# A change to a kernel

A Trainium2 kernel in raw Bass. Each change is traced through the code before it is run; then its result is given, and at the end why.

## The inputs

From the reference program:

~~~python
kernel_name = 'mk_decoder_preln_d2_seqx_r8_fa7af5'
~~~

The reference program's inputs, by name, type and shape:

~~~text
x: float32 [32, 64, 512]
ctx_4096: float32 [32, 64, 512]
mask_1x1xSxS2_ff0: float32 [1, 1, 64, 64]
mask_SxS2_bk0: bool [64, 64]
L0_attn_q_weight: float32 [512, 512]
L0_attn_q_scale: float32 [512]
L0_attn_k_weight: float32 [128, 512]
L0_attn_k_scale: float32 [128]
L0_attn_v_weight: float32 [128, 512]
L0_attn_v_scale: float32 [128]
L0_attn_o_weight: float32 [512, 512]
L0_attn_o_scale: float32 [512]
L0_xattn_Wq: float32 [4096, 512]
L0_xattn_Wk: float32 [1024, 512]
L0_xattn_Wv: float32 [1024, 512]
L0_xattn_Wo: float32 [512, 4096]
L0_xattn_q_norm_w: float32 [128]
L0_xattn_k_norm_w: float32 [128]
L0_ffn_c1_w: float32 [16, 512]
L0_ffn_c2_w: float32 [1792, 16]
L0_ffn_w1: float32 [1792, 512]
L0_ffn_w2t: float32 [1792, 512]
L1_attn_Wqkv: float32 [512, 544]
L1_attn_Wo: float32 [512, 512]
L1_xattn_w_q: float32 [512, 512]
L1_xattn_w_k: float32 [128, 512]
L1_xattn_w_v: float32 [128, 512]
L1_xattn_w_out: float32 [512, 512]
L1_ffn_weight: float32 [512, 512]
L1_ffn_lora_A: float32 [8, 512, 16]
L1_ffn_lora_B: float32 [8, 16, 512]
L1_ffn_gw1: float32 [32, 512]
L1_ffn_gb1: float32 [32]
L1_ffn_ln_gamma: float32 [32]
L1_ffn_ln_beta: float32 [32]
L1_ffn_gw2: float32 [8, 32]
L1_ffn_gb2: float32 [8]
~~~

## The kernel

This version passes the check below. Parts that the changes do not touch are left out, as marked.

~~~python
from contextlib import ExitStack
import numpy as np
import concourse.bass as bass
from concourse import mybir
F32 = mybir.dt.float32
F32R = mybir.dt.float32r
U8 = mybir.dt.uint8
ALU = mybir.AluOpType
ACT = mybir.ActivationFunctionType
AX_X = mybir.AxisListType.X
P = 128
D = 512
# ... lines 13 to 18 left out
SEQ = 64
# ... lines 20 to 67 left out
class LayerNorm:
    FIRST = {name: n + 1 for n, name in enumerate(
        ("stat0", "aggr0", "stat1", "aggr1", "inv0", "stat2", "aggr2", "inv1", "stat3", "aggr3", "inv2", "inv3"))}
    def __init__(self, mem, X, ident, eps, wrap=0, width=STOK, xn=None, by_tile=False, groups=NST, kept=None, had=False,
                 small=None):
        self.X, self.ident, self.eps, self.wrap = X, ident, eps, wrap
        self.small = mem.sb("ln_small", [P, 10 * ST]) if small is None else small
# ... lines 75 to 79 left out
        self.xn = mem.sb("xn", [P, ST, D]) if xn is None else xn
        if kept is None:
# ... lines 82 to 85 left out
        first = by_tile or had
        self.stat = mem.sig("ln_stat", ST + ST + 1, groups, ST + ST + 1 if first else 0)
        self.sd_ready = mem.sig("ln_sd_ready", 1, groups, 1 if first else 0)
# ... lines 89 to 174 left out
def small_attention(nc, signals, kinds, X, consts, drams, prefix, early=None, out=None, lead=None):
    ident, eps, ones, headmask = consts["ident"], consts["eps"], consts["ones"], consts["headmask"]
    sign, pair = kinds == ("sign",), kinds == ("alibi", "cross")
    assert sign or pair
    NG = NST * len(kinds)
# ... lines 180 to 186 left out
    plan = attention_plan(NG, pair)
    SLOTS = len(plan)
    with ExitStack() as ctx:
# ... lines 190 to 218 left out
        if sign:
            scraw = mem.sb("scales_raw", [P, KC + 2])
            scp = mem.sb("scales_mean", [P, KC + 2])
            qs = mem.sb("q_scale", [P, KC])
            osc = mem.sb("o_scale", [P, D])
            sum_q = vT
            ysc = rv[:, :, :].rearrange("p k n -> p (k n)")
            unused = mem.sb("unused_root", [P, 1])
            sum_k = mem.sb("k_abs_sum", [P, P])
            sum_v = mem.sb("v_abs_sum", [P, P])
            sum_o = rk[:, :, :].rearrange("p k n -> p (k n)")
            early_of = [(early[0][:, k, st * STOK:(st + 1) * STOK], early[1][:, k, st * STOK:(st + 1) * STOK], raw[:, k, :])
                        for st, raw in ((0, rq), (1, ro)) for k in range(KC)]
            early_of += [(early[2][0][:, k, :], early[2][1][:, k, :], rq[:, k, :]) for k in range(KC)]
            EARLY = {2 * NP + n: n for n in range(3 * KC)}
        S = [mem.ps2(f"S{n}") for n in range(2)]
        G = [mem.ps(f"G{n}") for n in range(2)]
        TP = mem.ps("TP")
        O = mem.ps("O")
        n_small = 16 * (2 if sign else 4)
        small = mem.sig("small_landed", n_small, 1)
        w_landed = [mem.sig(f"weight_landed_{n}", 16, 1 if sign else 3, 16 if pair and n < 3 else 0) for n in range(4)]
        w_hi = mem.sig("weights_hi", 4 if sign else 27, 1, len(LEAD) if pair else 0)
        w_lo = mem.sig("weights_lo", 0 if sign else 25, 1, len(LEAD) if pair else 0)
        w_lo_v = mem.sig("weights_lo_by_vector", 0 if sign else 2, 1)
        w_abs = mem.sig("weights_abs", 4 if sign else 0, 1)
        w_sum = mem.sig("weights_summed", 2 if sign else 0, 1)
        pre_pe = mem.sig("prologue_pe", 2 if sign else 0, 1)
        if sign:
            x_first = mem.sig("x_landed_first", 16, 1)
            x_second = mem.sig("x_landed_second", 16, 1)
            x_rest = mem.sig("x_landed_rest", 16, 1)
            constants = mem.sig("constants_landed", 32, 1)
            e_landed = mem.sig("early_landed", 16 * 3, 1)
            e_hi, e_lo = mem.sig("early_hi", 3 * KC, 1), mem.sig("early_lo", 3 * KC, 1)
        PRE = 5 if sign else 2
        pre = mem.sig("prologue_vector", PRE, 1)
        pre_pool = mem.sig("prologue_pool", 7 if sign else 1, 1)
        def sig(name, per):
            return mem.sig(name, per, NG)
        k_done, kbd_ready = sig("k_product", 1), sig("kbd_ready", 1)
        q_done, q_ready = sig("q_product", KC), sig("q_ready", KC)
        vt_done, vt_ready = sig("vT_product", 1), sig("vT_ready", 1)
        v_done, v_ready = sig("v_turned", 1), sig("v_ready", 1)
        s_done = sig("scores", NP)
        s_read = sig("scores_read", 0 if sign else 2 * NP)
        summed = sig("vector_chain", NP)
        inv_ready = sig("inverse_sums", NP)
        norm_ready = sig("probabilities", 2 * NP)
        max_ready = sig("row_max_ready", 2 * NP)
        sub_ready = sig("shifted", 2 * NP)
        exp_ready = sig("exponentials", 2 * NP)
        t_done, pt_ready = sig("probs_turned", 2 * NP), sig("PT_ready", 2 * NP)
        pv_done = sig("values_product", NP)
        oh_ready, ol_ready = sig("oT_hi_ready", ST), sig("oT_lo_ready", ST)
        y_done = sig("y_product", ST)
        y_added = sig("y_added", ST * (2 if sign else 1))
        if pair:
            ctx_landed = mem.sig("ctx_landed", 32)
            cth_ready, ctl_ready = mem.sig("ctx_hi_ready", KC), mem.sig("ctx_lo_ready", KC)
        PK = lambda w: w[:, :, :]
        raws = [(rk, Wk), (rq, Wq), (rv, Wv), (ro, Wo)]
        if sign:
            pieces = {(0, name): (PK(raw), [PK(w[0])], n) for n, (name, (raw, w)) in enumerate(zip("kqvo", raws))}
            piece_order = [(0, name) for name in "kqvo"]
        else:
            columns = {name + str(c): (raws[n][0][:, :, c * P:(c + 1) * P],
                                       [w[:, :, c * P:(c + 1) * P] for w in raws[n][1]], n)
                       for n, name in ((1, "q"), (3, "o")) for c in range(KC)}
            whole = {name: (PK(raws[n][0]), [PK(w) for w in raws[n][1]], n) for n, name in ((0, "k"), (2, "v"), (3, "o"))}
            piece_order = [(0, name) for name in ("k", "q0", "q1", "q2", "q3", "v", "o0", "o1", "o2", "o3")]
            piece_order += [(1, name) for name in ("k", "q0", "v", "q1", "q2", "q3", "o0", "o1", "o2", "o3")]
            piece_order += [(2, name) for name in ("k", "q0", "v", "q1", "q2", "q3", "o")]
            pieces = {(g, name): {**columns, **whole}[name] for g, name in piece_order}
            pieces[2, "v"] = rv[:, :, 0:GW], [w[:, :, 0:GW] for w in Wv], 2
            pieces[2, "o"] = ro[:, 0, :], [w[:, 0, :] for w in Wo], 3
        PIECE = {item: n for n, item in enumerate(piece_order)}
        BY_VECTOR = [(1, "o0"), (1, "o1")]
        BY_POOL = [item for item in piece_order if item not in BY_VECTOR]
        def weight_slots(s):
            found = [(1, name) for at, name in ((NP * 2 + 3, "k"), (NP * 2 + 4, "q0"), (NP * 2 + 5, "v"), (NP * 2 + 7, "q1"),
                                                (NP * 3 + 1, "q2"), (NP * 3 + 2, "q3"), (NP * 4 + 5, "o0"), (NP * 4 + 5, "o1"),
                                                (NP * 4 + 5, "o2"), (NP * 4 + 5, "o3")) if at == s]
# ... lines 302 to 308 stand in the diff
            for part in plan[s]:
# ... lines 310 to 316 stand in the diff
        bank_no, had_by, last_in = {}, {}, {}
        for k, item in enumerate(order):
            n = sum(other in wide for other in order[:k]) % len(banks) if item in wide and pair else k % 2
            if n in last_in:
                had_by[item] = last_in[n]
            bank_no[item], last_in[n] = n, item
        bank_of = {item: banks[n] for item, n in bank_no.items()}
        def freed(item):
            i, name = item
            if i >= NG and name[0] != "x":
                return experts.freed(i - NG, name)
            if name == "o_scale":
                return pre, pre.at(0, 4)
            if name == "k":
                return kbd_ready, kbd_ready.at(i, 1)
            if name == "vt":
                return vt_ready, vt_ready.at(i, 1)
            if name == "vp":
                return v_ready, v_ready.at(i, 1)
            c = int(name[-1])
            if name[0] == "x":
                return ln.lo_ready, ln.lo_ready.at(i, c + 1)
            if name[0] == "q":
# ... lines 340 to 346 stand in the diff
            rows = [item for item in filled(s, 1) if item[1][0] == "x"]
# ... lines 348 to 353 stand in the diff
        def stats_slots(i):
            late = {NG + 1: {NP * 7 + 2: (0, 1), NP * 7 + 3: (2, 3)}, NG + 2: {NP * 7 + 7: (0, 1), NP * 8: (2, 3)},
                    NG + 3: {NP * 8 + 3: (0, 1), NP * 8 + 4: (2,), NP * 8 + 5: (3,)}}
            return late[i] if i > NG else {NP * (i - 2) + 3: (0, 1), NP * (i - 2) + 4: (2, 3)}
        def norm_slots(i):
            late = {NG + 1: {NP * 7 + 5: (0, 1), NP * 7 + 6: (2, 3)}, NG + 2: {NP * 8 + 2: (0, 1, 2, 3)},
                    NG + 3: {NP * 8 + 5: (0, 1, 2, 3)}}
            return late[i] if i > NG else {NP * (i - 2) + 6: (0, 1), NP * (i - 2) + 7: (2, 3)}
        def sd_slot(i):
            late = {NG + 1: NP * 7 + 4, NG + 2: NP * 8 + 1, NG + 3: None}
            return late[i] if i > NG else NP * (i - 2) + 5
        def stage_slots(i):
            return {NP * (i - 2) + 6: (0, 1), NP * (i - 2) + 8: (2, 3)}
        if pair:
            ln.other, ln.in_other = (cth, ctl), (NG + 1, NG + 3)
            experts = Experts(mem, X, consts, drams[2], out, ln, {
                "W": Wq, "A": Wk, "G": [w[:, :, 0:GW] for w in Wv], "B": [w[:, 0, :] for w in Wo],
                "landing": ro[:, 1:4, :].rearrange("p k n -> p (k n)"), "work": qT[:, 0, :, :].rearrange("p k n -> p (k n)"),
                "tmp": table[:, :, :, :, :].rearrange("p a b h s -> p (a b h s)").rearrange("p (i n) -> p i n", i=NST),
                "rows": craw, "spread": T[:, 0:NST, :, :].rearrange("p u h s -> p u (h s)"),
                "weighted": PT[:, :, :, :, :].rearrange("p u c g n -> p u (c g n)"),
                "hi": oh[:, :, :, :].rearrange("p t c n -> p t (c n)"), "lo": ol[:, :, :, :].rearrange("p t c n -> p t (c n)")})
        block = ctx.enter_context(nc.Block())
        @block.sync
        def _(eng):
            def load_weight(g, n):
                dst = pieces[2, "kqvo"[n]][0] if g == 2 and n != 1 else PK(raws[n][0])
                eng.dma_start(dst, drams[g]["kqvo"[n]]).then_inc(w_landed[n].sem, 16)
            def load_context(i, half):
                eng.dma_start(craw[:, :, :], drams[1]["ctxT"][:, 2 * half:2 * half + 2, (i % NST) * STOK:(i % NST + 1) * STOK])\
                   .then_inc(ctx_landed.sem, 16)
            if sign:
                for n in range(3):
                    load_weight(0, n)
                load_x(eng, X, drams[0]["x"], 1, 2).then_inc(x_second.sem, 16)
                eng.dma_start(scraw[:, :], drams[0]["scales"]).then_inc(small.sem, 16)
                eng.dma_start(osc[:, :], drams[0]["o_scale"].partition_broadcast(P)).then_inc(small.sem, 16)
                load_x(eng, X, drams[0]["x"], 2, NST).then_inc(x_rest.sem, 16)
                load_weight(0, 3)
                eng.wait_ge(pre_pool.sem, pre_pool.at(0, 7))
                for st, dst in ((0, rq), (1, ro)):
                    eng.dma_start(dst[:, :, :], drams[0]["next_ctxT"][:, :, st * STOK:(st + 1) * STOK])\
                       .then_inc(e_landed.sem, 16)
                eng.wait_ge(e_lo.sem, e_lo.at(0, KC))
                eng.dma_start(rq[:, :, :].rearrange("p k n -> p (k n)"), drams[0]["next_kv"][:, 0:KC * D])\
                   .then_inc(e_landed.sem, 16)
            else:
                for half in range(2):
                    eng.dma_start(table[half * SEQ:(half + 1) * SEQ, :, :, :, :], drams[0]["alibi"])\
                       .then_inc(small.sem, 16)
                    eng.dma_start(mraw[half * SEQ:(half + 1) * SEQ, :], drams[1]["mask"]).then_inc(small.sem, 16)
                load_weight(0, 3)
                load_context(NST, 0)
                for n, name in enumerate(("k", "q3", "v", "o3")):
                    eng.wait_ge(w_lo.sem, w_lo.at(0, BY_POOL.index((0, name)) + 1))
                    load_weight(1, n)
                for i in range(NST, NG):
                    for half in range(2):
                        if i > NST or half > 0:
                            eng.wait_ge(cth_ready.sem, cth_ready.at(i - NST, 2 * half))
                            eng.wait_ge(ctl_ready.sem, ctl_ready.at(i - NST, 2 * half))
                            load_context(i, half)
                    if i == NST:
                        for n, name in enumerate(("k", "q3", "v")):
                            eng.wait_ge(w_lo.sem, w_lo.at(0, BY_POOL.index((1, name)) + 1))
                            load_weight(2, n)
                    if i == NST + 2:
                        eng.wait_ge(w_lo.sem, w_lo.at(0, BY_POOL.index((1, "o3")) + 1))
                        eng.wait_ge(w_lo_v.sem, w_lo_v.at(0, len(BY_VECTOR)))
                        load_weight(2, 3)
                        experts.load(eng)
                experts.store(eng)
        @block.scalar
        def _(eng):
            def keep(item):
                i, name = item
                if i in ("act", "vec"):
                    if i == "act" and name[:2] == "sd":
                        ln.scalar_sd(eng, int(name[2:]))
                    elif i == "act":
# ... lines 434 to 454 left out
                elif name == "vt":
                    eng.wait_ge(vt_done.sem, vt_done.at(i, 1))
                    eng.activation(vT[:, :], bank[:, :], ACT.Copy).then_inc(vt_ready.sem, 1)
                elif name == "vp":
# ... lines 459 to 461 left out
                    for e in range(2):
                        rows = slice(e * SEQ, (e + 1) * SEQ)
                        last = eng.activation(Vbd[rows, i % 2, :, :, e * HD:(e + 1) * HD],
                                              bank[rows, :].rearrange("p (b j d) -> p b j d", b=SB, j=4), ACT.Copy)
# ... lines 466 to 504 left out
            if sign:
# ... lines 506 to 508 left out
                keep((0, "x0"))
                ln.scalar_first_sd(eng, 2)
                keep((0, "x1"))
                ln.scalar_first_sd(eng, 3)
                weight_hi(0, "k")
                keep((0, "x2"))
                weight_abs(0)
                keep((0, "x3"))
# ... lines 517 to 524 left out
            for item in first:
# ... lines 526 to 565 left out
        def _(eng):
# ... lines 567 to 595 left out
            if sign:
# ... lines 597 to 603 left out
                for s in range(1, SLOTS + 1):
# ... lines 605 to 607 left out
                    for i, name in plan[s - 1][1] + (plan[s][0] if s < SLOTS else []):
# ... lines 609 to 639 left out
        def _(eng):
# ... lines 641 to 693 left out
            def take(item):
# ... lines 695 to 702 left out
                elif name == "o_scale":
# ... lines 704 to 802 left out
        def _(eng):
# ... lines 804 to 810 left out
            def part(w, f):
                return f(w[0]) if sign else (f(w[0]), f(w[1]))
            def make(item):
# ... lines 814 to 822 left out
                if name == "o_scale":
# ... lines 824 to 827 left out
                elif i >= NG:
                    if (i, name) in ((NG, "ta"), (NG, "ga"), (NG, "m0")):
                        weights_ready(i, {"t": "k", "g": "v", "m": "q3"}[name[0]])
                    experts.make(eng, i - NG, name, bank)
                elif name == "k":
# ... lines 833 to 841 left out
                    products(eng, bank[:, :], [(part(Wk, lambda w: w[:, k, :]), (kv_hi[:, k, :], kv_lo[:, k, :]))
                                               for k in range(KC)]).then_inc(k_done.sem, 1)
                elif name[0] == "q":
# ... lines 845 to 850 left out
                    products(eng, bank[:, :], [(part(Wq, lambda w: w[:, k, c * P:(c + 1) * P]),
                                                (ln.hi[:, k, :], ln.lo[:, k, :])) for k in range(KC)])\
                        .then_inc(q_done.sem, 1)
                elif name == "vt":
# ... lines 855 to 857 left out
                    products(eng, bank[:, :], [(part(Wv, lambda w: w[:, k, :]), (kv_hi[:, k, :], kv_lo[:, k, :]))
# ... lines 859 to 868 left out
                else:
# ... lines 870 to 874 left out
                    products(eng, bank[:, :], [((oh[:, t % 2, k, :], ol[:, t % 2, k, :]),
                                                part(Wo, lambda w: w[:, k, :])) for k in range(KC)])\
                        .then_inc(y_done.sem, 1)
            def scores(s):
                i, p = divmod(s, NP)
                t, half = divmod(p, 2)
                if p < 2:
                    eng.wait_ge(q_ready.sem, q_ready.at(i, 2 * half + 2))
                    eng.wait_ge(kbd_ready.sem, kbd_ready.at(i, 1))
                if s >= 2:
                    free = sub_ready if sign else s_read
                    eng.wait_ge(free.sem, free.at(0, 2 * (s - 2) + 2))
                for cc in range(2):
                    for b in range(2):
                        for r in range(2):
                            rows = slice(r * SEQ, (r + 1) * SEQ)
                            tok = t * P + b * SEQ
                            at = r * D + cc * 4 * SEQ
                            last = eng.matmul(S[s % 2][b * SEQ:(b + 1) * SEQ, at:at + 4 * SEQ],
                                              qT[rows, i % 2, 2 * half + cc, tok:tok + SEQ],
                                              Kbd[rows, i % 2, 2 * t + b, :, :], start=True, stop=True,
                                              tile_position=(r * SEQ, b * SEQ))
                last.then_inc(s_done.sem, 1)
            def turn(u):
                eng.wait_ge(norm_ready.sem, norm_ready.at(0, u + 1))
                if u >= 1:
                    eng.wait_ge(pt_ready.sem, pt_ready.at(0, u))
                for j in range(4):
                    last = eng.transpose(TP[:, j * P:(j + 1) * P], T[:, u % RING, 2 * j:2 * j + 2, :], ident[:, :])
                last.then_inc(t_done.sem, 1)
            def values(s):
                i, p = divmod(s, NP)
                t, half = divmod(p, 2)
                eng.wait_ge(pt_ready.sem, pt_ready.at(0, 2 * s + 2))
                if p == 0:
                    eng.wait_ge(v_ready.sem, v_ready.at(i, 1))
                if half == 0 and s >= 2:
                    eng.wait_ge(ol_ready.sem, ol_ready.at(0, s // 2))
                for b in range(2):
                    for r in range(2):
                        for g in range(2):
                            pair = 2 * r + g
                            out = O[pair * 2 * HD:(pair + 1) * 2 * HD, :].rearrange("p (c n) -> p c n", c=KC)
                            last = eng.matmul(out[:, 2 * half:2 * half + 2, b * SEQ:(b + 1) * SEQ],
                                              Vbd[:, i % 2, 2 * t + b, pair, :],
                                              PT[:, (2 * s + r) % PTS, :, g, b * SEQ:(b + 1) * SEQ],
                                              start=True, stop=True, tile_position=(0, pair * 2 * HD))
                last.then_inc(pv_done.sem, 1)
            def sum_scales():
                eng.wait_ge(w_sum.sem, w_sum.at(0, 2))
                eng.wait_ge(pre_pool.sem, pre_pool.at(0, 4))
                for c in range(KC):
                    eng.matmul(O[:, c:c + 1], sum_q[:, c * P:(c + 1) * P], ones[:, 0:1], start=True, stop=True)
                eng.matmul(O[:, KC:KC + 1], sum_k[:, :], ones[:, 0:1], start=True, stop=True)
                eng.matmul(O[:, KC + 1:KC + 2], sum_v[:, :], ones[:, 0:1], start=True, stop=True)\
                    .then_inc(pre_pe.sem, 1)
            if sign:
                eng.wait_ge(constants.sem, constants.at(0, 32))
            for item in order[:len(first)]:
                make(item)
                if sign and item[1] == "q0":
                    sum_scales()
            for s in range(SLOTS):
                if LAG <= s < LASTP + LAG:
                    turn(2 * (s - LAG))
                if s < LASTP:
                    scores(s)
                if LAG + 1 <= s < LASTP + LAG + 1:
                    values(s - LAG - 1)
                for item in filled(s, 0):
                    make(item)
                if LAG <= s < LASTP + LAG:
                    turn(2 * (s - LAG) + 1)
                for item in filled(s, 1):
                    make(item)
            def free(n):
                sig, count = freed(last_in[n])
                eng.wait_ge(sig.sem, count)
            if pair:
                experts.tensor_rest(eng, TP, O, banks, free, lambda: weights_ready(NG, "o"))
LEAD = ("k", "q0", "q1", "q2", "q3", "v")
def attention_plan(groups, experts):
    n = 2 * ST
    plan = []
    for i in range(groups + 1):
        j = i + 1
# ... lines 961 to 968 stand in the diff
            b[0], b[1] = [(j, "x0"), (j, "x1")], [(j, "x2"), (j, "x3")]
            b[2], b[3] = [(j, "k")], [(j, "q0")]
        if j < groups:
            b[4], b[5], a[6], b[6], b[7] = [(j, "vt")], [(j, "q1")], [(j, "vp")], [(j, "q2")], [(j, "q3")]
            if not late:
                a[7] = [(i, "y0")]
        if later and i < groups:
            a[0] = [(i - 1, "y0")]
        if i > 0:
            for t in range(1, ST):
                if j < groups or experts:
                    a[2 * t - 1].append((i - 1, f"y{t}"))
                else:
                    b[2 * t - 2].append((i - 1, f"y{t}"))
        if j == groups and not experts:
            b[6].append((i, "y0"))
        if j == groups and experts:
            a[7] = [(i, "y0")]
            b[0], b[1], b[2], b[3] = [(j, "x0"), (j, "x1")], [(j, "x2"), (j, "x3")], [(j, "ta")], [(j, "ga")]
            a[4], b[4], b[5] = [(j, "gb")], [(j, "m0")], [(j, "m1")]
            a[6], b[6], b[7] = [(j, "m2")], [(j + 1, "x0"), (j + 1, "x1")], [(j + 1, "x2"), (j + 1, "x3")]
        plan += [[a[p], b[p]] for p in range(n if i < groups else 5)]
    if experts:
        at, y = n * groups, groups - 1
        m0, m1, m2, m3 = (groups + m for m in range(NST))
        plan[at:] = [
            [[(m0, "m3")], [(m1, "ta")]],
            [[(y, "y1")], [(m1, "ga")]],
            [[(m1, "gb"), (m1, "m0")], [(m1, "m1")]],
            [[(y, "y2")], [(m1, "m2"), (m2, "x0"), (m2, "x1")]],
            [[(m2, "x2"), (m2, "x3"), (m1, "m3")], [(y, "y3")]],
            [[("act", f"sd{m3}"), (m2, "ta")], [(m2, "ga")]],
            [[(m2, "gb"), (m3, "x0"), (m3, "x1"), (m3, "x2"), (m3, "x3"), ("act", "square0"), ("vec", "var0"),
              ("act", "root0"), ("vec", "scale0")], [(m2, "m0"), (m2, "m1")]],
            [[(m3, "ta"), (m3, "ga")], [(m2, "gt"), (m3, "gb"), (m2, "m2")]],
            [[("act", "square1"), ("vec", "var1"), ("act", "root1"), ("vec", "scale1"), (m2, "gp"), (m2, "m3")], []]]
    return plan
INTER = 1792
EARLY_W1 = 4
LANDED_W1 = 6
BLK = 32
QW = 448
NQ = INTER // QW
QB = QW // BLK
CHUNKS = INTER // P
FIRST = [q * QW // P for q in range(NQ + 1)]
def sparse_ffn(nc, signals, X, consts, a, lead, nexts):
    NU = ST * NQ
    NORM = 6
    ROOMS = 3
    with ExitStack() as ctx:
        mem = Memory(ctx, nc, "ffn", signals)
        W1 = lead["W1"]
        W2 = [mem.sb(f"w2_{n}", [P, CHUNKS, D], F32R) for n in range(2)]
        C1, C2, room = lead["C1"], lead["C2"], lead["room"]
        rank = mem.sb("block_rank", [P, BLK])
        ln = LayerNorm(mem, X, consts["ident"], consts["eps"], groups=NST + 1, xn=lead["xn"], kept=lead["xnT"], had=True)
        rT = mem.sb("rT", [P, STOK], F32R)
        maxes = mem.sb("block_max", [P, 4, QB])
        bmax, zmax = maxes[:, 0:2, :], maxes[:, 2:4, :]
        E1 = mem.sb("one_hot", [P, 3, QB, BLK])
        HM = mem.sb("h_kept", [P, 2, INTER])
        hh = lead["hh"]
        hl = mem.sb("hT_lo", [P, 2, 4 * P], F32R)
        I = [mem.ps(f"I{n}") for n in range(2)]
        H = [mem.ps(f"H{n}") for n in range(2)]
        TP = [mem.ps(f"TP{n}") for n in range(2)]
        Y = [mem.ps(f"Y{n}") for n in range(2)]
        def first_piece(q, k):
            at = slice(2 * k, 2 * k + 2)
            return 2 * QW, a["w1T"][:, at, q * QW:(q + 1) * QW], [w[q][:, at, :] for w in W1]
        def second_piece(c):
            at = slice(2 * c, 2 * c + 2)
            return 2 * D, a["w2"][:, at, :], [w[:, at, :] for w in W2]
        pieces = [first_piece(q, k) for q in range(NQ) for k in range(2)]
        pieces += [second_piece(c) for c in range(CHUNKS // 2)]
        SECOND_AT = 2 * NQ
        LOW_BY_VECTOR = {3: (9,), 5: (11,), 6: (13,)}
        LOW_BY_POOL = {0: (6,), 1: (7,), 2: (8,), 3: (10,), 5: (12,), 6: (14,)}
        def raw(n):
# ... lines 1049 to 1253 left out
        def second(eng, i, u, inside=None):
# ... lines 1255 to 1262 left out
            for m in range(FIRST[q], FIRST[q + 1]):
# ... lines 1264 to 1268 left out
                if inside is not None and j == 2:
                    inside()
                for lhs, rhs in ((h, w), (h, v), (l, w)):
                    last = eng.matmul(Y[t % 2][:, :], lhs, rhs, start=(m == 0 and lhs is h and rhs is w),
                                      stop=(m == CHUNKS - 1 and lhs is l))
# ... lines 1274 to 1344 left out
class Experts:
    BATCH = ((0, NST - 1), (NST - 1, NST))
    ORDER = (3, 0, 1, 2)
    def __init__(self, mem, X, consts, a, out, ln, room):
# ... lines 1349 to 1351 left out
        self.tmp, self.rows, self.spread, self.tw = room["tmp"], room["rows"], room["spread"], room["weighted"]
# ... lines 1353 to 1416 left out
    def store(self, eng):
        rows = self.out.rearrange("(t p) d -> p t d", p=P)
        for n, m in enumerate(self.ORDER):
            for t in range(0, ST, 2 if n < NST - 1 else 1):
# ... lines 1421 to 1423 left out
                eng.dma_start(rows[:, at:at + more, :], self.X[:, at * D:(at + more) * D].rearrange("p (t d) -> p t d", d=D))\
# ... lines 1425 to 1429 left out
    def make(self, eng, m, name, bank):
# ... lines 1431 to 1439 left out
        elif name == "gb":
# ... lines 1441 to 1443 left out
            for t in range(ST):
                last = eng.matmul(bank[:, t * GW:(t + 1) * GW], self.rows[0:GW, m % 2, t * P:(t + 1) * P], self.ident[0:GW, 0:GW],
# ... lines 1446 to 1467 left out
    def scalar_keep(self, eng, m, name, bank):
# ... lines 1469 to 1471 left out
        elif name == "ga":
# ... lines 1473 to 1475 left out
            eng.activation(self.rows[0:GW, m % 2, :], bank[0:GW, :], ACT.Copy).then_inc(self.r_kept.sem, 1)
# ... lines 1477 to 1539 left out
    def choose(self, eng, b, bank):
        n = self.width(b)
        g, g2, z, zm = self.g[:, 0:n, :], self.g2[:, 0:n, :], self.z[:, 0:n, :], self.zm[:, 0:n]
        first, second = (self.oh[:, k, self.tiles(b), :] for k in range(2))
# ... lines 1544 to 1547 left out
        for k, (src, pick) in enumerate(((g, first), (g2, second))):
            best = self.best[:, k, 0:n]
            if k:
                self.step(eng, eng.scalar_tensor_tensor(g2, first, -3.0e38, g, ALU.mult, ALU.add))
# ... lines 1552 to 1557 left out
        for k, pick in enumerate((first, second)):
# ... lines 1559 to 1680 left out
NG = 8
# ... lines 1682 to 1685 left out
def cross_attention(nc, signals, X, consts, a, early, room, lead):
# ... lines 1687 to 1698 left out
    with ExitStack() as ctx:
# ... lines 1700 to 1723 left out
        S = [mem.ps(f"S{n}") for n in range(2)]
# ... lines 1725 to 2007 left out
        def _(eng):
# ... lines 2009 to 2032 left out
            for j in range(PASSES):
# ... lines 2034 to 2109 left out
                if j == LAST:
                    eng.wait_ge(c_hi.sem, c_hi.at(0, 1))
                    for lo in (P // 4, 3 * P // 4):
                        part = slice(lo, lo + P // 4)
                        eng.tensor_tensor(C2[part, :], c2raw[part, :], C2[part, :].bitcast(F32), ALU.subtract)\
# ... lines 2115 to 2151 left out
        def _(eng):
# ... lines 2153 to 2173 left out
            for j in range(PASSES):
# ... lines 2175 to 2231 left out
                def values(n):
# ... lines 2233 to 2242 left out
                    for b in range(2):
                        at = slice(b * SEQ, (b + 1) * SEQ)
                        for t in range(2):
                            rows = slice(t * SEQ, (t + 1) * SEQ)
                            last = eng.matmul(
                                o_bank(n, t)[:, :, at], V[rows, (st * NU + u) * 2 + b, gg * P:(gg + 1) * P],
                                PT[rows, u, :, at], start=True, stop=True)
                    last.then_inc(pv_done.sem, 1)
                def output(m):
# ... lines 2252 to 2260 left out
                    for h in range(NH):
                        x, y = (part[:, h, t * P:(t + 1) * P] for part in (oh, ol))
# ... lines 2263 to 2516 left out
def load_x(eng, X, x, first, last):
    return eng.dma_start(X[:, first * ST * D:last * ST * D].rearrange("p (t d) -> p t d", d=D),
                         x[first * STOK:last * STOK, :].rearrange("(t p) d -> p t d", p=P))
# ... lines 2520 to 2545 left out
def decoder(nc, a, out):
    with ExitStack() as ctx:
# ... lines 2548 to 2554 left out
        with ExitStack() as kept:
# ... lines 2556 to 2564 left out
            W, N, A = KC * D, KC * P, KC * QW
            landing, landing2 = shared("landing", W), shared("landing2", W + 2 * N)
            first = shared("rounded", 6 * W, F32R)
            with ExitStack() as kept3:
                second = shared("rounded2", 5 * W, F32R, kept3)
                ch, cl, kv0, kv1 = views(first, 2 * W, 2 * W, W, W)
# ... lines 2571 to 2573 left out
                small_attention(nc, signals, ("sign",), X, consts,
                                [{"q": a["L0q"], "k": a["L0k"], "v": a["L0v"], "o": a["L0o"],
                                  "scales": a["L0scales"], "o_scale": a["L0_attn_o_scale"], "x": a["x"],
# ... lines 2577 to 2579 left out
                xh, xl, c2, c1h, c1l, w00, w10, w01 = views(first, W, W, INTER, N, N, A, A, A)
# ... lines 2581 to 2587 left out
                _, _, q0, q1, k0, k1, v0, v1, noh, nol = views(first, W, W, W, W, N, N, N, N, 2 * N, 2 * N)
                lead.update({"rq": by(ro), "rk": by(rk), "rv": by(rv), "Wq": [by(q0), by(q1)], "Wk": [by(k0), by(k1)],
                             "Wv": [by(v0), by(v1)], "oh": halves(noh), "ol": halves(nol)})
                q0, q1, o0, o1, oh = views(second, W, W, W, W, W)
                raw, PT = views(landing2, W, 2 * N)
                cross_attention(nc, signals, X, consts, a, early,
                                {"Wq": [by(q0), by(q1)], "Wo": [by(o0), by(o1)], "oh": by(oh), "raw": by(raw),
# ... lines 2595 to 2634 left out
~~~

## The check

Each version is built for the chip and then run in the instruction-level simulator with its race detector on. The run must end, and the outputs must be finite and agree with the reference within bounds. A version can fail by a data race, a semaphore race, a deadlock, NaN or inf, wrong values, a read of memory that it has not written, or a refusal by the build. The simulator fills memory that was never written with NaN and refuses most reads of bytes that still belong to an earlier tile.

## Change 1, to the kernel above

~~~diff
--- before.py
+++ after.py
@@ -302,7 +302,7 @@
             found += [(2, name) for at, name in ((NP * 6 + 3, "k"), (NP * 6 + 4, "q0"), (NP * 6 + 5, "v"), (NP * 6 + 6, "q1"),
                                                  (NP * 6 + 7, "q2"), (NP * 7, "q3"), (NP * 8 + 6, "o")) if at == s]
             return found if pair else []
-        first = (["x0", "x1", "x2", "x3"] if sign else []) + ["k", "q0", "q1"]
+        first = (["x0", "x1", "x2", "x3"] if sign else []) + ["k", "q0", "q1", "q2"]
         order = [(0, name) for name in first]
         wide = set()
         for s in range(SLOTS):
@@ -310,7 +310,7 @@
                 order += [item for item in part if item[0] not in ("act", "vec")]
                 if s > LASTP:
                     wide.update(part)
-                if sign and s == 2 and part is plan[2][0]:
+                if sign and s == 4 and part is plan[4][0]:
                     order.append((0, "o_scale"))
         SQ = [S[n][:, r * D:(r + 1) * D] for n in range(2) for r in range(2)]
         banks = [x[:, :] for x in G] + SQ
@@ -340,7 +340,7 @@
                 return q_ready, q_ready.at(i, c + 1)
             return y_added, y_added.at(i, 2 * c + 1 if sign else c + 1)
         def filled(s, part):
-            return plan[s][part] + ([(0, "o_scale")] if sign and s == 2 and part == 0 else [])
+            return plan[s][part] + ([(0, "o_scale")] if sign and s == 4 and part == 0 else [])
         def taken_early(s, part):
             if s >= SLOTS - 1 or s >= LASTP:
                 return []
@@ -348,6 +348,8 @@
             ys = [item for item in filled(s, 0) if item[1][0] == "y"] if len(rows) == 2 else []
             if part == 0:
                 return ys
+            if s == 2:
+                return rows
             free = all(item in ys for item in filled(s, 0))
             follows = any(item[1][0] == "y" for item in filled(s + 1, 0))
             return rows if free and follows and len(rows) == len(filled(s, 1)) and rows[0][1] == "x0" else []
@@ -961,8 +963,8 @@
         late, later = 0 < i < groups and i % NST == 0, i > 1 and (i - 1) % NST == 0
         a, b = [[] for _ in range(n)], [[] for _ in range(n)]
         if i == 0:
-            a[0], b[0] = [(0, "q2")], [(0, "q3")]
-            a[1], b[1] = [(0, "vt")], [(j, "x0"), (j, "x1")]
+            a[0], b[0] = [(0, "q3")], [(j, "x0")]
+            a[1], b[1] = [(0, "vt")], [(j, "x1")]
             a[2], b[2] = [(0, "vp")], [(j, "x2"), (j, "x3")]
             a[3], b[3] = [(j, "k")], [(j, "q0")]
         elif j < groups:
~~~

### Trace

1. The hunks, in order.
 - `first` gains "q2" for both calls (sign and pair), which shifts the G0/G1 parity that follows.
 - `order` and `filled` move `o_scale` from slot 2 to slot 4, part 0. It touches a G bank, `pre` and `osc`.
 - `taken_early` returns the x rows of slot 2, part 1, affecting the order of Vector takes.
 - The plan for i == 0 now reads a[0]=q3(0), b[0]=x0(1), a[1]=vt(0), b[1]=x1(1). It touches `ln.hi`, `ln.lo`, G banks, `q_done` and `vt_done`.

2. Does moving q2 lose it or make it twice? The plan no longer lists (0,"q2"), while `order[:len(first)]` is made before the loop, so it is made once. In the pair call `LEAD` contains q2, so its weights are prepared early. In the sign call q2 reads the same whole Wq as q0 and q1.

3. Do the banks still rotate correctly? Sign: x0 G0, x1 G1, x2 G0, x3 G1, k G0, q0 G1, q1 G0, q2 G1, q3 G0, x0(1) G1, vt G0, x1 G1, vp G0, x2 G1, x3 G0, k(1) G1, q0(1) G0, o_scale G1, vt(1) G0, q1(1) G1. `had_by` and `freed` are computed from this same order. For example, vt has `q_ready.at(0, 4)` from q3, and q1(1) has `pre.at(0, 4)` from o_scale. In the pair call k starts on G0, q2 takes G1, q3 G0 and x0(1) G1, so the rotation agrees.

4. Is `o_scale` late for its consumer? For i = 0 `late` is false, so a[7] holds (0,"y0"); slot 4 comes before slot 7. Its source `sum_o` is a view of rk, while the sync queue's reloads after `pre_pool` 7 go to rq and ro. The printed lines show no overwrite of rk in between. `part is plan[4][0]` compares object identity, and a[4] is its own empty list, so the append happens once. The bodies of the o_scale branches are left out.

5. Can the early take in slot 2 block? `rows` is x2(1), x3(1). Tensor makes them after vp(0). x2 needs x1's `lo_ready`, an earlier take; x3 needs vp's `v_ready`, a Scalar copy. Neither needs Vector work that comes after x2 and x3 in these lists. The printed lines show no cycle, though the exact insertion point in the Vector loop is left out.

6. Which reads of `ln.hi` surround the moved x0? The q product reads `ln.hi[:, k, :]` and `ln.lo[:, k, :]` for every k; there is no group index, so one buffer serves groups 0 and 1. The vt product reads `kv_hi[:, k, :]` for every k. Context buffers and `cth_ready` exist only under `if pair`, and contexts load only for i from NST. So kv for group 0 must come from the normalised x, namely `ln.hi` and `ln.lo`, in both calls.

7. The old Tensor order was q2, q3, vt(0), x0(1). The Trainium skill's TensorE page says matmuls start and complete in program order, so a Scalar keep that waits for the x0 transpose also knew that vt(0) had finished reading. That alone protected the single buffer, it seems. The other groups match: k(j), vt(j), then q3(j) at b[7], all ahead of the next x0.

8. The new Tensor order is q3(0), x0(1), scores(1), vt(0). Completion of the x0 transpose covers q3 but says nothing of vt(0). By the new list Scalar keeps x0(1) before vt(0), and Vector makes the low part. Those writes fill chunk 0 of `ln.hi` and `ln.lo` with group 1's rows. Does vt(0) get ahead by a semaphore? vt's bank wait, `q_ready.at(0, 4)`, only delays vt. It does not delay the x0 keep. The bank wait of x0(1) is q2's `q_ready.at(0, 3)`, which does not cover vt either.

9. A wait on `vt_done.at(0, 1)` in the x keep would close this. That body is left out. Such a wait would not deadlock, since vt(0) needs only q3's copy, but the old order never needed it. A wait on `q_done` alone would be too weak. The experts' use of `ln.other` where a following x is made ahead of a previous m3 shows that order is normally what guards this buffer.

10. x1(1) at b[1] follows vt(0), so chunk 1 is safe, as are x2 and x3. The exposed bytes are chunk 0 alone.

11. Ranking: the write of chunk 0 against vt(0)'s read stands first, as an unordered access that the race detector should report before values are compared. The remaining doubt is the left-out x keep. The bank, o_scale and early-take places close on the printed lines. Forecast: a data race on the transposed, normalised x.

Verdict before the run: it fails with a data race (chance of passing: 36 in 100).

### Result

The version failed with a data race.

~~~text
RaceCondition: Single-core race (core 0)
READ(shared_rounded2) without proper synchronization with prior op WRITE(shared_rounded2) which is Activation instruction #27, but this READ is only synchronized with Activation instructions through #26.
Prior Instruction I-278 : ACT Activation wait:S[xn_turned]>=6 out=[dt.float32r@shared_rounded2_set+5120:[[10240, 128], [512, 4], [1, 128]]] in=[dt.float32@gqa_G1_set:[[512, 128], [1, 512]], 0, 1, 0] func=ActivationFunctionType.Copy  update:S[xnT_hi_ready]++1
Current Instruction I-1718 :  PE Matmult wait:S[weights_hi]>=4 out=[dt.float32@gqa_G0_set:[[512, 128], [1, 512]]] in=[dt.float32r@shared_rounded2_set+5120:[[10240, 128], [1, 512]], dt.float32r@shared_rounded2_set+4608:[[10240, 128], [1, 128]]] start_tensor_calc=True stop_tensor_calc=False tile_size=(128, 128) tile_position=(0, 0) 
~~~

## Trying a fix

Steps 6 to 8 found it: I-1718 is `vt`(0), reading Wv at 4608 and `ln.hi` at 5120; I-278, Activation #27, is the keep of `x0`(1). A repair must put `vt`(0) ahead of `x0`(1); `b[0]` keeps the early `x0`.

~~~diff
--- before.py
+++ after.py
@@ -964,6 +964,6 @@
         a, b = [[] for _ in range(n)], [[] for _ in range(n)]
         if i == 0:
-            a[0], b[0] = [(0, "q3")], [(j, "x0")]
-            a[1], b[1] = [(0, "vt")], [(j, "x1")]
+            a[0], b[0] = [(0, "q3")], [(0, "vt"), (j, "x0")]
+            a[1], b[1] = [], [(j, "x1")]
             a[2], b[2] = [(0, "vp")], [(j, "x2"), (j, "x3")]
             a[3], b[3] = [(j, "k")], [(j, "q0")]
~~~

TensorE now issues `vt`(0) before the transpose of `x0`(1), so the completion that the keep awaits also covers the last read of group 0's rows, in both calls. `vt` takes G1 after q2 and `x0` takes G0 after q3, and later parity is unchanged. The risks are a left-out loop step that expects `vt` in slot 1, and a fault of the moved `o_scale` or the early take that the race hid. A pass is more likely than not. Chance of passing: 70 in 100.

The patched version passed the check.

The run bears out the cause: with `vt`(0) issued before `x0`(1) the race is gone, though the patched version was not run on a chip. The patch cures the fault with no added wait. The try's "must put" is too strict: a wait that orders the keep of `x0`(1) after `vt`(0) would also order the two accesses, as step 9 saw. `x0`(1) stays in slot 0, and the distance between it and `vt`(0) is given up. Placing `vt`(0) in `a[0]` behind q3 would give the same product order. The `o_scale` move and the early take passed only together with the rest.

## Why change 1 failed

The rule: the bytes of a buffer that serves two groups may be refilled only after their last reader has completed. The Trainium skill's TensorE page says matmuls complete in program order, so before the change the x0 turn's completion also covered the reads of vt(0), issued ahead of it. No separate wait was needed. A chip is harmed: engines run independently, and vt(0) can take group 1's rows.

The trace in hindsight. The forecast was right, and by the right cause. Steps 6 to 8 decided it.

Steps 8 and 10 hold in "chunk 0" only if a chunk means one tile of tokens, and are false if it means one k index: x0 writes 128 token columns for each of the four k indices, as the message's `[512, 4], [1, 128]` shows.

Step 9 is false in "vt(0) needs only q3's copy": the message shows that vt(0) also waits for `weights_hi` to reach 4, so its claim that the wait would not deadlock is not proved by the printed lines. Step 9 also rested on the left-out x keep, and step 7's "That alone protected" is too strong: in the old order Scalar kept vt(0), with its own wait on `vt_done`, before it kept x0(1). The message settles that no sufficient wait orders the read and that write. The overlap on `ln.lo` is likely; the message names one write alone. Step 1 is false in that adding "q2" to `first` shifts the G0/G1 parity: q2 was already the next item in `order`, so it stays on G1, and only the x0/vt swap and the o_scale move change later banks. The bank numbers in step 3 recount correctly. The patched version keeps the o_scale move and slot 2's early take, so those closings hold in the simulator.

To carry over. When a plan moves the next group's transpose ahead of a product that still reads the single normalised buffer, check which completion the overwriting copy really waits for; a wait that covers only products issued before that read does not cover the read.
